# A change to a kernel

A Trainium2 kernel in raw Bass. Each change is traced through the code before it is run; then its result is given, and at the end why.

## The inputs

From the reference program:

~~~python
kernel_name = 'mk_conv_seq_d4_conv_nchw128_r2_38d5db'
~~~

The reference program's inputs, by name, type and shape:

~~~text
x: float32 [32, 64, 56, 56]
L0_conv_w1: float32 [64, 64, 3, 3]
L0_conv_gamma1: float32 [64]
L0_conv_beta1: float32 [64]
L0_conv_w2: float32 [64, 64, 3, 3]
L0_conv_gamma2: float32 [64]
L0_conv_beta2: float32 [64]
L1_conv_ln_g: float32 [64]
L1_conv_ln_b: float32 [64]
L1_conv_in_proj_w: float32 [64, 16]
L1_conv_conv_w: float32 [32, 4]
L1_conv_conv_b: float32 [32]
L1_conv_x_proj_w: float32 [33, 32]
L1_conv_dt_proj_w: float32 [32, 1]
L1_conv_dt_proj_b: float32 [32]
L1_conv_A_log: float32 [32, 16]
L1_conv_D: float32 [32]
L1_conv_out_proj_w: float32 [16, 32]
L2_conv_W1: float32 [32, 4, 64]
L2_conv_b1: float32 [32, 4]
L2_conv_W2: float32 [32, 4, 4, 3, 3]
L2_conv_b2: float32 [32, 4]
L2_conv_W3: float32 [32, 64, 4]
L2_conv_b3: float32 [32, 64]
L3_conv_k_td: float32 [9, 64, 64]
L3_conv_k_dt: float32 [9, 64, 64]
L3_conv_k_lr: float32 [9, 64, 64]
L3_conv_k_rl: float32 [9, 64, 64]
~~~

## The kernel

This version passes the check below. Parts that the changes do not touch are left out, as marked.

~~~python
from contextlib import ExitStack
import concourse.bass as bass
from concourse import mybir
ALU = mybir.AluOpType
ACT = mybir.ActivationFunctionType
F32 = mybir.dt.float32
BF16 = mybir.dt.bfloat16
F32R = mybir.dt.float32r
P = 128
C = 64
HC = 4
GR = 4
DI = 32
NS = 16
H = W = 56
HW = H * W
HALF = W // 2
PIX = H * HALF
KW = 9
KS = 5
PADS = 2
EPS = 1e-5
PE_AT = {0: ["tap0"], 1: ["last3", "tap1"], 2: ["tap2", "tap3"], 3: ["z"], 4: ["project"], 5: ["lnc"], 6: ["bc0"],
         7: ["dt"], 8: ["sum0", "bc1"], 9: ["lnv"], 11: ["sum1"], 14: ["sum2"]}
ACT_AT = {0: ["prescale"], 2: ["cast0"], 4: ["relu"], 5: ["silu", "u", "z", "exp"], 6: ["evacuate", "cast1"], 7: ["lnc"], 8: ["bc0"],
          9: ["dt"], 10: ["dt2", "bc1"], 11: ["lnv"], 15: ["shift"]}
DVE_AT = {3: ["gate"], 14: ["min"]}
POOL_AT = {1: ["add_x"], 2: ["rest0"], 6: ["rest1"], 11: ["delta_log"], 12: ["scale"], 14: ["delta_u"]}
SP_AT = {1: ["copy"], 7: ["part0"], 10: ["part1"], 12: ["part2"], 13: ["store"]}
LEAD = {"du": 3, "decay": 4, "drive": 1, "load": 11}
SLOTS = 16
TASKS = [{"tap0": "u"}.get(n, n) for j in range(16) for n in PE_AT.get(j, ())
         if n[:2] in ("bc", "ln", "z", "dt") or n == "tap0"]
PACK_A = [("conv1", 6 * P), ("conv2", 6 * P), ("halves", P), ("vecs", 5)]
PACK_C = [("gate_in", 2 * P), ("spread_bc", 2 * P), ("reduce_n", 4 * DI), ("skip", P), ("proj_out", C),
          ("residual", 2 * C), ("centre", P), ("average", P), ("vecs", 6)]
PACK_P = [("conv_in", 2 * P), ("taps", 4 * P), ("select_d", 4 * P), ("dt_rows", 2 * P), ("a_log", 16)]
PACK_D = [("w1b1", C + 1), ("w2", 9 * P), ("w3", C), ("ident", C), ("b3", C), ("ones", 1), ("b2", 1)]
PACK_S = [("scan", 4 * KS * P)]
def columns(pack):
    at, out = 0, {}
    for name, n in pack:
        out[name] = (at, at + n)
        at += n
    return out, at
def build(nc, x, pack_a, pack_c, pack_p, pack_d, pack_s, out):
    N = x.shape[0]
    PAIRS = N // 2
    QT = 4
    QR = HALF // QT
    QN = QR * W
    T = 448
    TR = T // W
    KT = HW // T
    ST = 2 * KT
    UN = 4 * GR
    IMG = 8
    GROUPS = N // IMG
    GP = PAIRS // GROUPS
    SPAN = GP * ST
    RB = 8
    NB = H // RB
    BN = RB * HALF
    BLOCKS = NB * IMG
    XIN = 4
# ... lines 66 to 70 left out
    y1 = nc.dram_tensor("y1_pairs", (N, P, PIX), F32, kind="Internal").ap()
    y2 = nc.dram_tensor("y2_nchw", (N, C, H, W), F32, kind="Internal").ap()
    copies = nc.dram_tensor("delta_copy", (2, P, T), F32, kind="Internal").ap()
    x3 = nc.dram_tensor("x3_column_pairs", (N, P, H + 2, HALF + 1), F32, kind="Internal").ap()
    with ExitStack() as ctx:
        def sem(name):
            return ctx.enter_context(nc.semaphore(name))
        def sb(stack, name, shape, dt=F32):
            return stack.enter_context(nc.sbuf_tensor(name, shape, dt))
        ps = ctx.enter_context(nc.psum_tensor("ps", [P, 8, 512], F32))
# ... lines 81 to 89 left out
        with ExitStack() as m:
            R = sb(m, "R", [P, IMG, PIX])
# ... lines 92 to 97 left out
            rest = sb(m, "rest", [P, T])
            dlt = sb(m, "dlt", [P, 2, T])
            xn = sb(m, "xn", [P, 3 + HW])
            wc = sb(m, "wc", [P, ncc])
# ... lines 102 to 108 left out
            xcen = sb(m, "xcen", [P, T])
            dexp = sb(m, "dexp", [P, T])
            drelu = sb(m, "drelu", [P, T])
            dln = sb(m, "dln", [P, T])
            dq = sb(m, "dq", [P, T])
            parts = sb(m, "parts", [P, 3, T], BF16)
            otile = sb(m, "otile", [P, 2, TR, HALF + 1])
# ... lines 116 to 126 left out
                da = sb(states, "da", [P, SLOTS, T])
                hs = sb(states, "hs", [P, UN, T + 1])
            R2 = sb(m, "R2", [P, IMG, PIX])
        phase_done = sem("phase_done")
        pack_in = sem("pack_in")
        wa_in = sem("wa_in")
        def barrier(e, k):
            e.drain().then_inc(phase_done, 1)
            e.wait_ge(phase_done, 5 * k)
        def conv_sems(s):
            return {n: sem(f"{s}_{n}") for n in (
                "weights_ready", "in_loaded0", "in_loaded1", "padded", "high", "split",
                "conv_done", "psum_free",
                "stored0", "stored1", "out_ready", "stat_chain", "stat_mean", "stat_halves",
                "stat_var", "stat_rstd")}
        sa, sbm = conv_sems("a"), conv_sems("b")
        pads_zeroed = sem("pads_zeroed")
        S = {n: sem("c_" + n) for n in (
            "gates", "zeroed", "prep", "wdt_mm", "ready", "ln_loaded", "x_scaled", "x_summed", "x_relu", "centred",
            "squared", "var_copied", "rstd", "scaled", "xn_ready",
            "tmp_done", "u_ready", "sz_ready", "d_abs", "d_relu", "d_exp", "d_ln", "d_w", "d_q",
            "d_s1", "d_s2", "d_min", "delta", "delta_u",
            "cast", "rest", "split", "stacked",
            "dlt_stored", "bc_ready", "du_spread", "exp_done", "dbu_done", "scan_done", "prod_done",
            "y_summed", "y_gated", "out_mm", "out_evac", "out_stored0", "out_stored1")}
        spread_in = [sem(f"c_spread_in{i}") for i in range(SLOTS)]
        D = {n: sem("d_" + n) for n in (
            "gates", "zeroed", "x3_zeroed", "prep_mm", "prep_v", "cv_done", "cv_evac", "mm", "row", "copied")}
        ws_in = [sem(f"d_ws_in{i}") for i in range(2)]
        xin_loaded = [sem(f"d_xin_loaded{i}") for i in range(XIN)]
        img_stored = [sem(f"d_img_stored{i}") for i in range(IMG)]
        def vec_a(i):
            return wa[:, ca["vecs"][0] + i:ca["vecs"][0] + i + 1]
        def vec_c(i):
            return wc[:, cc["vecs"][0] + i:cc["vecs"][0] + i + 1]
        def wps(name, i, n):
            a = cp[name][0] + i * n
            return wp[:, a:a + n]
        def wcs(name, i, n):
            a = cc[name][0] + i * n
            return wc[:, a:a + n]
        SCALE1, SHIFT1, SCALE2, SHIFT2 = 10, 11, 12, 13
        def col(i, n=1):
            return bn[:, i:i + n]
# ... lines 171 to 184 left out
        def split_high(v, s, n, b, ready, count):
            v.wait_ge(ready, count)
            if not isinstance(n, int) or n:
                v.wait_ge(s["conv_done"], n * 4)
            v.tensor_copy(xparts[:, b, 0, :, :], xpad[:, b, :, :]).then_inc(s["high"], 1)
        def split_low(v, s, n, b):
            v.wait_ge(s["high"], n + 1)
            v.tensor_tensor(xparts[:, b, 1, :, :], xpad[:, b, :, :], xparts[:, b, 0, :, :].bitcast(F32), ALU.subtract)\
                .then_inc(s["split"], 1)
        def conv_dve(v, s, ready, i, b, last=False):
            n = i * 2 + b
            for q in range(QT):
                if q == 0 and not last:
                    split_high(v, s, n + 1, 1 - b, *ready(i + b, 1 - b))
                if q == 2 and not last:
                    split_low(v, s, n + 1, 1 - b)
                v.wait_ge(s["conv_done"], n * 4 + (q + 5))
                if q == 0:
                    v.wait_ge(s[f"stored{b}"], i * s["store_steps"] + 16)
                v.tensor_copy(yout[:, b, q * QN:(q + 1) * QN], ps[:, b * QT + q, 0:QN]).then_inc(s["out_ready"], 1)
                v.bn_stats(stats[:, i * 8 + (b * QT + q), :], ps[:, b * QT + q, 0:QN]).then_inc(s["psum_free"], 1)
        def convs_dve(v, s, ready):
            split_high(v, s, 0, 0, *ready(0, 0))
            split_low(v, s, 0, 0)
            with v.Fori(0, PAIRS - 1) as i:
                for b in range(2):
                    conv_dve(v, s, ready, i, b)
            conv_dve(v, s, ready, PAIRS - 1, 0)
            conv_dve(v, s, ready, PAIRS - 1, 1, last=True)
        def batch_stats(v, s, g0, scale, shift):
            n = [0]
            def step(ins):
                n[0] += 1
                ins.then_inc(s["stat_chain"], 1)
                v.wait_ge(s["stat_chain"], n[0])
            v.wait_ge(s["psum_free"], 8 * PAIRS + 8)
            step(v.bn_aggr(col(0, 2), stats[:, :, :]))
            step(v.tensor_copy(col(2), col(0)))
            v.scalar_tensor_tensor(col(3), col(0), col(0), col(1), ALU.mult, ALU.add).then_inc(s["stat_mean"], 1)
            v.wait_ge(s["stat_halves"], 1)
            step(v.tensor_copy(col(4, 2), ps[:, 0, 0:2]))
            step(v.tensor_scalar(col(6), col(4), -1.0, None, ALU.mult))
            v.scalar_tensor_tensor(col(7), col(4), col(6), col(5), ALU.mult, ALU.add).then_inc(s["stat_var"], 1)
            v.wait_ge(s["stat_rstd"], 2)
            step(v.tensor_scalar(col(7), col(7), EPS, -0.5, ALU.add, ALU.mult))
# ... lines 230 to 234 left out
        def rstd_act(a, s):
            a.wait_ge(s["stat_var"], 1)
            a.activation(col(14), col(7), ACT.Ln, bias=vec_a(4)).then_inc(s["stat_rstd"], 1)
            a.wait_ge(s["stat_rstd"], 1)
            a.activation(col(8), col(14), ACT.Exp, scale=-0.5).then_inc(s["stat_rstd"], 1)
        def halves_pe(pe, s):
            pe.wait_ge(s["stat_mean"], 1)
            pe.matmul(ps[:, 0, 0:2], wa[:, ca["halves"][0]:ca["halves"][1]], col(2, 2),
                      start=True, stop=True).then_inc(s["stat_halves"], 1)
        sa["store_steps"], sbm["store_steps"] = 16, 32
        UB = [0, 1, 2, 0, 1, 2, 0, 1, 2, 3, 0, 1, 2, 3]
        assert len(UB) == ST
        BC = ["bc0", "bc1"]
        AHEAD = [(n, k) for k in range(3) for n in ("lnc", "lnv")] + [(n, 0) for n in ["u", "z", "dt"] + BC] + \
            [(n, 1) for n in ("u", "z", "dt")]
        BASE = len(AHEAD)
        AT = {}
# ... lines 252 to 255 left out
        ORDER = list(AT)
        TMP = len(AT)
        assert TMP % 2 == 0
        DU_BANK, SCNN_BANK, TMP_BANK, Y_BANK, O_BANK = 0, 4, 5, 7, 7
# ... lines 260 to 275 left out
            def tmp(self, name):
                i = AT[(self.t, name)]
                return self.p * TMP + (i + BASE), (i + BASE) % 2
            def two_back(self, name):
                i = AT[(self.t, name)] - 2
                t, back = ORDER[i]
                st = Step(self.p, t if i >= 0 else t - ST)
                return back, st.next if back.startswith("bc") else st.ln if back.startswith("ln") else st.far
        class Ahead:
            def __init__(self, k):
                self.k, self.ahead = k, True
                self.par, self.next, self.next_u = 0, 0, 0
                self.far, self.far_s, self.far_k, self.far_u, self.far_xn = k, 0, k, UB[k], k + 1
                self.ln, self.ln_k, self.ln_pair, self.ln_out = k, k, 0, 0
            def tmp(self, name):
                i = AHEAD.index((name, self.k))
                return i, i % 2
            def two_back(self, name):
                i = AHEAD.index((name, self.k)) - 2
                return AHEAD[i] if i >= 0 else None
        def wait_bank(pe, st, name):
# ... lines 297 to 302 left out
            elif back.startswith("ln"):
                pe.wait_ge(S["squared" if back == "lnc" else "var_copied"], n + 1)
            elif back == "z":
                pe.wait_ge(S["sz_ready"], n + 2)
            else:
                pe.wait_ge(S[{"u": "u_ready", "dt": "d_relu"}[back]], n + 1)
        def tmp_pe(pe, st, name, emit):
            n, bank = st.tmp(name)
            wait_bank(pe, st, name)
            emit(ps[:, TMP_BANK + bank, 0:T]).then_inc(S["tmp_done"], 1)
        def conv_tap(pe, st, k):
            n, bank = st.tmp("u")
            if k == 0:
                wait_bank(pe, st, "u")
                pe.wait_ge(S["xn_ready"], st.far_xn)
            a = st.far_k * T + k
            mm = pe.matmul(ps[:, TMP_BANK + bank, 0:T], wtap[:, st.far_s, k, :], xn[:, a:a + T],
                           start=(k == 0), stop=(k == 3))
            if k == 3:
                mm.then_inc(S["tmp_done"], 1)
        def pe_task(pe, st, name):
            if name == "z":
                def emit(o):
                    a = st.far_k * T + 3
                    return pe.matmul(o, wcs("gate_in", st.far_s, P), xn[:, a:a + T], start=True, stop=True)
            elif name == "dt":
                pe.wait_ge(S["u_ready"], st.far + 1)
                def emit(o):
                    return pe.matmul(o, wdt[:, :], u[:, st.far_u, :], start=True, stop=True)
            elif name.startswith("bc"):
                def emit(o):
                    return pe.matmul(o, wcs("spread_bc", int(name[2:]), P), u[:, st.next_u, :], start=True, stop=True)
            elif name == "lnc":
                pe.wait_ge(S["x_relu"], st.ln + 1)
                def emit(o):
                    return pe.matmul(o, wcs("centre", 0, P), xres[:, :], start=True, stop=True)
            else:
                pe.wait_ge(S["squared"], st.ln + 1)
                def emit(o):
                    return pe.matmul(o, wcs("average", 0, P), lnx[:, :], start=True, stop=True)
            tmp_pe(pe, st, name, emit)
        def act_task(a, st, name):
            if name != "dt2":
                n, bank = st.tmp(name)
                src = ps[:, TMP_BANK + bank, 0:T]
                a.wait_ge(S["tmp_done"], n + 1)
            if name == "u":
                if not st.ahead:
                    a.wait_ge(S["y_gated"], st.tile + 2)
                a.activation(u[:, st.far_u, :], src, ACT.Silu, bias=vec_c(2)).then_inc(S["u_ready"], 1)
            elif name == "z":
                a.activation(sz[:, st.far_u, :], src, ACT.Silu).then_inc(S["sz_ready"], 1)
            elif name == "dt":
                if not st.ahead or st.k:
                    a.wait_ge(S["delta"], st.far)
                a.activation(dexp[:, :], src, ACT.Abs, bias=vec_c(3)).then_inc(S["d_abs"], 1)
                a.activation(drelu[:, :], src, ACT.Relu, bias=vec_c(3)).then_inc(S["d_relu"], 1)
                a.wait_ge(S["d_abs"], st.far + 1)
                a.activation(dexp[:, :], dexp[:, :], ACT.Exp, scale=-1.0).then_inc(S["d_exp"], 1)
            elif name == "dt2":
                a.wait_ge(S["d_exp"], st.far + 1)
                a.activation(dln[:, :], dexp[:, :], ACT.Ln, bias=1.0).then_inc(S["d_ln"], 1)
                a.activation(dq[:, :], dexp[:, :], ACT.Identity, bias=1.0).then_inc(S["d_w"], 1)
                a.wait_ge(S["d_w"], st.far + 1)
                a.activation(dq[:, :], dq[:, :], ACT.Identity, bias=vec_c(4)).then_inc(S["d_q"], 1)
            elif name.startswith("bc"):
                if not st.ahead:
                    a.wait_ge(S["prod_done"], st.tile * UN + UN)
                a.copy(bsp[:, st.par, int(name[2:]), :], src).then_inc(S["bc_ready"], 1)
            elif name == "lnc":
                if not (st.ahead and st.k == 0):
                    a.wait_ge(S["xn_ready"], st.ln)
                a.copy(xcen[:, :], src).then_inc(S["centred"], 1)
                a.activation(lnx[:, :], src, ACT.Square).then_inc(S["squared"], 1)
            else:
                a.activation(lny[:, :], src, ACT.Ln, bias=vec_c(5)).then_inc(S["var_copied"], 1)
                a.wait_ge(S["var_copied"], st.ln + 1)
                a.activation(lny[:, :], lny[:, :], ACT.Exp, scale=-0.5).then_inc(S["rstd"], 1)
        def ln_load(sp, st):
            if not (st.ahead and st.k == 0):
                sp.wait_ge(S["scaled"], st.ln)
            a = st.ln_k * T
            for dst, src in ((lnx, x), (lny, y2)):
                v = src.rearrange("(g n) c h w -> g (n c) (h w)", n=2)
                sp.dma_start(dst[:, :], v[st.ln_pair, :, a:a + T]).then_inc(S["ln_loaded"], 16)
        def ln_prescale(a, st):
            a.wait_ge(S["ln_loaded"], (st.ln + 1) * 32)
            a.activation(lny[:, :], lny[:, :], ACT.Identity, bias=col(SHIFT2), scale=col(SCALE2))\
                .then_inc(S["x_scaled"], 1)
        def ln_sum(g, st):
            g.wait_ge(S["x_scaled"], st.ln + 1)
            g.tensor_tensor(lny[:, :], lny[:, :], lnx[:, :], ALU.add).then_inc(S["x_summed"], 1)
        def ln_relu(a, st):
            a.wait_ge(S["x_summed"], st.ln + 1)
            if not (st.ahead and st.k == 0):
                a.wait_ge(S["centred"], st.ln)
            a.activation(xres[:, :], lny[:, :], ACT.Relu).then_inc(S["x_relu"], 1)
        def ln_scale(g, st):
            g.wait_ge(S["rstd"], st.ln + 1)
            g.tensor_tensor(xcen[:, :], xcen[:, :], lny[:, :], ALU.mult).then_inc(S["scaled"], 1)
        def ln_shift(a, st):
            a.wait_ge(S["scaled"], st.ln + 1)
            if not st.ahead:
                a.wait_ge(S["out_mm"], st.ln_out + 2)
            k = st.ln_k * T + 3
            a.activation(xn[:, k:k + T], xcen[:, :], ACT.Identity, bias=vec_c(1), scale=vec_c(0)).then_inc(S["xn_ready"], 1)
        def delta_log(g, st):
            if not (st.ahead and st.k == 0):
                g.wait_ge(S["delta"], st.far)
            g.wait_ge(S["d_q"], st.far + 1)
            g.tensor_tensor(dq[:, :], dexp[:, :], dq[:, :], ALU.subtract).then_inc(S["d_s2"], 1)
            g.wait_ge(S["d_s2"], st.far + 1)
            g.tensor_tensor(dln[:, :], dln[:, :], dq[:, :], ALU.add).then_inc(S["d_s1"], 1)
        def delta_min(v, st):
            v.wait_ge(S["d_s1"], st.far + 1)
            v.tensor_tensor(dln[:, :], dln[:, :], dexp[:, :], ALU.min).then_inc(S["d_min"], 1)
        def delta_times_u(g, st):
            if not (st.ahead and st.k == 0):
                g.wait_ge(S["dlt_stored"], st.far * 16)
                g.sem_inc(S["gates"], 1)
                g.wait_ge(S["split"], st.far)
                g.sem_inc(S["gates"], 1)
            g.wait_ge(S["d_min"], st.far + 1)
            g.tensor_tensor(dlt[:, 0, :], dln[:, :], drelu[:, :], ALU.add).then_inc(S["delta"], 1)
            g.wait_ge(S["delta"], st.far + 1)
            g.sem_inc(S["gates"], 1)
            g.wait_ge(S["u_ready"], st.far + 1)
            g.tensor_tensor(dlt[:, 1, :], dlt[:, 0, :], u[:, st.far_u, :], ALU.mult).then_inc(S["delta_u"], 1)
        def cast_part(a, st, part):
            if part == 0:
                a.wait_ge(S["delta_u"], st.next + 1)
                if not st.ahead:
                    a.wait_ge(S["stacked"], st.next * 192)
                src = dlt[:, 1, :]
            else:
                a.wait_ge(S["rest"], st.next + 1)
                src = rest[:, :]
            a.copy(parts[:, part, :], src).then_inc(S["cast"], 1)
        def rest_of(g, st, part):
            g.wait_ge(S["cast"], st.next * 2 + part + 1)
            if part == 0:
                g.tensor_tensor(rest[:, :], dlt[:, 1, :], parts[:, 0, :], ALU.subtract).then_inc(S["rest"], 1)
            else:
                g.tensor_tensor(parts[:, 2, :], rest[:, :], parts[:, 1, :], ALU.subtract).then_inc(S["split"], 1)
        def stack_part(sp, st, part):
            if not st.ahead and part == 0:
                sp.wait_ge(S["du_spread"], (st.next - 1) * UN + 1)
                sp.sem_inc(S["gates"], 1)
            if part < 2:
                sp.wait_ge(S["cast"], st.next * 2 + (part + 1))
            else:
                sp.wait_ge(S["split"], st.next + 1)
            for grp in range(GR):
                sp.dma_start(stack[DI * part:DI * (part + 1), st.par, grp, :],
                             parts[DI * grp:DI * (grp + 1), part, :]).then_inc(S["stacked"], 16)
        def copy_delta(sp, st):
            if not st.ahead:
                sp.wait_ge(S["exp_done"], st.tile * UN + 2)
                sp.sem_inc(S["gates"], 1)
            sp.wait_ge(S["delta"], st.next + 1)
            sp.dma_start(copies[st.par], dlt[:, 0, :]).then_inc(S["dlt_stored"], 16)
        def load_spread(sp, st, j, first=False):
            b, grp = j // GR, j % GR
            if j == 0:
                sp.wait_ge(S["dlt_stored"], st.tile * 16 + 16)
                sp.sem_inc(S["gates"], 1)
            if not first:
                sp.wait_ge(S["scan_done"], (st.tile - 1) * UN + (j + 9))
            lo = DI * grp + 8 * b
            src = copies[st.t % 2, lo:lo + 8].partition_broadcast(NS)
            sp.dma_start(da[:, j % SLOTS, :], src).then_inc(spread_in[j % SLOTS], 16)
        def unit(st, j):
            return (st, j) if j < UN else (Step(st.p, st.t + 1) if st.t + 1 < ST else Step(st.p + 1, 0), j - UN)
        def spread_du(pe, st, j):
            b, grp = j // GR, j % GR
            if j == 0:
                pe.wait_ge(S["stacked"], (st.tile + 1) * 192)
            pe.wait_ge(S["scan_done"], st.tile * UN + j + 5)
            pe.matmul(ps[:, DU_BANK + j % 4, 0:T], seld[0:96, b, :], stack[:, st.t % 2, grp, :],
                      start=True, stop=True).then_inc(S["du_spread"], 1)
        def decay(a, st, j):
            a.wait_ge(spread_in[j % SLOTS], st.tile * (UN // SLOTS * 16) + (j // SLOTS + 1) * 16)
            a.activation(da[:, j % SLOTS, :], da[:, j % SLOTS, :], ACT.Exp, scale=nega[:, j:j + 1])\
                .then_inc(S["exp_done"], 1)
        def drive(v, st, j):
            n = st.tile * UN + j
            v.wait_ge(S["du_spread"], n + 2)
            if j == 0:
                v.wait_ge(S["bc_ready"], st.tile * 2 + 1)
            du = ps[:, DU_BANK + j % 4, 0:T]
            v.tensor_tensor(du, du, bsp[:, st.t % 2, 0, :], ALU.mult).then_inc(S["dbu_done"], 1)
        def scan(v, st, j):
            n = st.tile * UN + j
            v.wait_ge(S["exp_done"], n + 3)
            v.wait_ge(S["dbu_done"], n + 3)
            if j % GR == 0:
                v.wait_ge(S["y_summed"], st.tile * 4 + (j // GR + 1))
            first = st.t % KT == 0
            v.tensor_tensor_scan(hs[:, j, 1:T + 1], da[:, j % SLOTS, :], ps[:, DU_BANK + j % 4, 0:T],
                                 0.0 if first else hs[:, j, T:T + 1], ALU.mult, ALU.add)\
                .then_inc(S["scan_done"], 1)
        def times_c(g, st, j):
            n = st.tile * UN + j
            g.wait_ge(S["scan_done"], n + 9)
            if j == 0:
                g.wait_ge(S["bc_ready"], st.tile * 2 + 2)
            g.tensor_tensor(hs[:, j, 0:T], hs[:, j, 1:T + 1], bsp[:, st.t % 2, 1, :], ALU.mult)\
                .then_inc(S["prod_done"], 1)
        def sum_states(pe, tile, b, ub=None):
            if b == 0:
                pe.wait_ge(S["y_gated"], tile + 2)
                pe.wait_ge(S["out_evac"], tile * 2 + 3)
                pe.matmul(ps[:, Y_BANK, 0:T], wcs("skip", 0, P), u[:, ub, :], start=True, stop=False)
            for grp in range(GR):
                pe.wait_ge(S["prod_done"], tile * UN + b * GR + grp + 17)
                mm = pe.matmul(ps[DI * grp:DI * (grp + 1), Y_BANK, 0:T], wcs("reduce_n", b, DI),
                               hs[:, b * GR + grp, 0:T], start=False, stop=(b == 3))
            mm.then_inc(S["y_summed"], 1)
        def gate(v, tile, ub):
            v.wait_ge(S["y_summed"], tile * 4 + 8)
            v.wait_ge(S["out_mm"], tile + 2)
            v.wait_ge(S["sz_ready"], tile + 2)
            v.tensor_tensor(yg[:, :], ps[:, Y_BANK, 0:T], sz[:, ub, :], ALU.mult).then_inc(S["y_gated"], 1)
        def project_out(pe, tile, s, k):
            pe.wait_ge(S["y_gated"], tile + 3)
            pe.wait_ge(S["out_evac"], tile * 2 + 3)
            for odd, lo in ((1, 0), (0, C)):
                pe.matmul(ps[lo:lo + C, O_BANK, 0:T // 2], wcs("proj_out", 0, C), yg[:, odd:T:2], start=True, stop=False)
            for odd, lo in ((1, 0), (0, C)):
                mm = pe.matmul(ps[lo:lo + C, O_BANK, 0:T // 2], wcs("residual", s, C),
                               xn[:, 3 + k * T + odd:3 + k * T + T:2], start=False, stop=True)
            mm.then_inc(S["out_mm"], 1)
        def evacuate(a, tile, par, n_before):
            a.wait_ge(S["out_mm"], tile + 3)
            a.wait_ge(S[f"out_stored{par}"], n_before * 16 + 16)
            for half, slot in ((0, 1), (1, 0)):
                src = ps[C * half:C * half + C, O_BANK, 0:T // 2].rearrange("p (r j) -> p r j", j=HALF)
                a.copy(otile[C * half:C * half + C, par, :, slot:slot + HALF], src).then_inc(S["out_evac"], 1)
        def store(sp, tile, par, img, k):
            sp.wait_ge(S["out_evac"], tile * 2 + 5)
            sp.dma_start(x3[img, :, 1 + k * TR:1 + (k + 1) * TR, :], otile[:, par, :, :]).then_inc(S[f"out_stored{par}"], 16)
        def ended(p, t):
            tile = p * ST + (t - 1)
            tt = (t - 1) % ST
            par = tt % 2
            before = p * KT + (t // 2 if par else (t - 1) // 2)
            img = (p * 2 + (N - 1)) % N if t == 0 else p * 2 + tt // KT
            return tile, UB[tt], tt // KT, tt % KT, par, before, img
        TAIL_BANK = 3
        COPIES = 1 + 55 + 28 + 1 + 110
        STEPS = 220
        def direction(m):
            return 0 if m < 56 else 1 if m < 112 else 2 if m < 167 else 3
        def position(m):
            return {0: m, 1: 110 - m, 2: m - 111, 3: 221 - m}[direction(m)]
        def mms_before(m):
            return m - 1 if m < 112 else m - 2
        def last_of(d):
            return 55 * (d + 1)
        def events():
            out = [("block", b) for b in range(IMG + 3)]
            blocks = list(range(IMG + 3, BLOCKS))
            for m in range(1, 222):
                if m == 111:
                    continue
                out.append(("step", m))
                if blocks and m // RB + 1 < NB:
                    out.append(("block", blocks.pop(0)))
                    if blocks and blocks[0] < (m + 1) // RB * IMG + IMG:
                        out.append(("block", blocks.pop(0)))
            return out
        EVENTS = events()
        assert len(EVENTS) == BLOCKS + STEPS
        COST = {"block": 2.24, "step": 1.87}
        LATE = {"dve": 2, "act": 6, "load": -8}
        def slots_of_events():
            first, last, gap = UN + 8, SPAN * UN - 8, 6
            whole = sum(COST[e[0]] for e in EVENTS)
            at, done = {}, 0.0
            for e in EVENTS:
                slot = first + int(done / whole * (last - gap - first)) + (gap if e[0] == "step" and e[1] >= 112 else 0)
                at.setdefault(slot, []).append(e)
                done += COST[e[0]]
            return at
        EV_AT = slots_of_events()
        def events_at(t, j, late):
            return EV_AT.get(t * UN + j - late, ())
        PREVIOUS = dict(zip(EVENTS[1:], EVENTS))
        def bank_free(pe, G, event):
            kind, n = PREVIOUS.get(event, ("step", 0))
            if kind == "block":
                pe.wait_ge(D["cv_evac"], G * BLOCKS + (n + 2))
            else:
                pe.wait_ge(D["row"], G * STEPS + (mms_before(n) + 2 if n else 1))
        def conv_block(pe, G, b, bank=SCNN_BANK):
            if bank == SCNN_BANK:
                bank_free(pe, G, ("block", b))
            pe.wait_ge(xin_loaded[b % XIN], G * (BLOCKS // XIN * 16) + (b // XIN * 16 + 16))
            pe.wait_ge(D["cv_evac"], G * BLOCKS + (b + 1))
            for ky in range(3):
                for ab in range(2):
                    mm = pe.matmul(ps[:, bank, 0:BN], lw[:, ky * 2 + ab, :],
                                   xin[:, b % XIN, ky:ky + RB, ab:ab + HALF],
                                   start=(ky + ab == 0), stop=(ky + ab == 3))
            mm.then_inc(D["cv_done"], 1)
# ... lines 608 to 623 left out
        def block_out(v, G, b, bank=SCNN_BANK, R=R):
            k, i = b // IMG, b % IMG
            v.wait_ge(D["cv_done"], G * BLOCKS + (b + 1 + XIN))
            if k == 0 and bank == SCNN_BANK:
                v.wait_ge(img_stored[i], G * 32 + 32)
            v.tensor_tensor(R[:, i, k * BN:(k + 1) * BN], ps[:, bank, 0:BN],
                            bedge[:, 0 if k == 0 else 2 if k == NB - 1 else 1, :], ALU.add).then_inc(D["cv_evac"], 1)
        def copied_by(m):
            d = direction(m)
            return m - 3 if d == 0 else m // 2 + 27 + m % 2 if d == 1 else 139 if m == 167 else max(m - 30, 85)
        def new_row(v, G, m, R=R):
# ... lines 635 to 644 left out
            v.scalar_tensor_tensor(pv[:, m % 4, :, PADS:PADS + HALF],
                                   ps[:, SCNN_BANK, 0:IMG * HALF].rearrange("p (n j) -> p n j", j=HALF),
                                   0.0, cur, ALU.max, ALU.add).then_inc(D["row"], 1)
        def first_row(a, G, R=R):
            a.wait_ge(D["cv_evac"], G * BLOCKS + (IMG + 1))
            a.wait_ge(D["row"], G * STEPS + 1)
            a.copy(pv[:, 0, :, PADS:PADS + HALF], R[:, :, 0:HALF]).then_inc(D["copied"], 1)
        def keep_row(a, G, m, R=R):
            d, r = direction(m), position(m)
            new = pv[:, m % 4, :, PADS:PADS + HALF]
            if d == 0:
                a.wait_ge(D["row"], G * STEPS + (m + 1))
                a.copy(R[:, :, r * HALF:(r + 1) * HALF], new).then_inc(D["copied"], 1)
            elif d == 1:
                if m % 2:
# ... lines 660 to 669 left out
                if m == 110:
                    a.wait_ge(D["copied"], G * COPIES + (56 + 28 + 1))
                    src = R[:, :, :].rearrange("p n (j w) -> p n j w", w=W)
                    a.copy(pv[:, 3, :, PADS:PADS + HALF], src[:, :, :, 0]).then_inc(D["copied"], 1)
            else:
                a.wait_ge(D["row"], G * STEPS + (mms_before(m) + 2))
                a.wait_ge(D["copied"], G * COPIES + (m - 27 if d == 3 else 86))
                dst = R[:, :, :].rearrange("p n (j w) -> p n j w", w=W)
                a.copy(dst[:, :, :, r:r + 1].rearrange("p n j w -> p n (j w)"), new).then_inc(D["copied"], 1)
        def put_image(a, G, i, half, R=R):
            if i == 0 and half == 0:
                a.wait_ge(D["zeroed"], 2)
                a.wait_ge(D["copied"], G * COPIES + 1)
            image = (G * IMG + (N - 2 * IMG)) % N + i
            rows = out[image].rearrange("c (r two) w -> c r two w", two=2)
            a.dma_start(rows[:, :, 1 - half, :], R[C * half:C * half + C, i, :].rearrange("p (r w) -> p r w", w=W))\
                .then_inc(img_stored[i], 16)
        def load_block(sp, G, b):
            k, i = b // IMG, b % IMG
            if b == 0:
                sp.wait_ge(S["out_stored0"], G * (SPAN // 2 * 16) + 16)
                sp.sem_inc(D["gates"], 1)
                sp.wait_ge(S["out_stored1"], G * (SPAN // 2 * 16) + 32)
                sp.sem_inc(D["gates"], 1)
            sp.wait_ge(D["cv_done"], G * BLOCKS + (b + 1))
            image = (G * IMG + (N - IMG)) % N + i
            sp.dma_start(xin[:, b % XIN, :, :], x3[image, :, k * RB:k * RB + RB + 2, :]).then_inc(xin_loaded[b % XIN], 16)
        def load_taps(sp, G, d):
            sp.wait_ge(D["row"], G * STEPS + (55 * d + 1))
            n = (d + 1) % 4
            sp.dma_start(ws[:, n % 2, :], pack_s[:, n * KS * P:(n + 1) * KS * P]).then_inc(ws_in[n % 2], 16)
        def middle(m):
            return m % 55 == 30 if m < 111 else (m - 1) % 55 == 30
# ... lines 703 to 707 left out
            def load_x(i, b):
                im = i * 2 + b
                rows = x[im].rearrange("c (r two) w -> c r two w", two=2)
                sp.dma_start(xpad[0:C, b, 1:HALF + 1, 1:W + 1], rows[:, :, 1, :]).then_inc(sa[f"in_loaded{b}"], 16)
                sp.dma_start(xpad[C:P, b, 0:HALF, 1:W + 1], rows[:, :, 0, :]).then_inc(sa[f"in_loaded{b}"], 16)
# ... lines 713 to 863 left out
        def _(a):
# ... lines 865 to 869 left out
            def store_y1(i, b):
                a.wait_ge(sa["out_ready"], i * 8 + (b + 1) * QT)
                a.dma_start(y1[i * 2 + b], yout[:, b, :]).then_inc(sa[f"stored{b}"], 16)
# ... lines 873 to 879 left out
            def norm(i, b, first):
                a.wait_ge(sbm[f"in_loaded{b}"], (i + 1) * 16)
                if not first:
                    a.wait_ge(sbm["split"], i * 2 + (b - 1))
                for half, slot in ((0, 1), (1, 0)):
                    o = slice(C * half, C * half + C)
                    a.activation(xpad[o, b, slot:slot + HALF, 1:W + 1],
                                 yin[o, b, :].rearrange("p (r w) -> p r w", w=W), ACT.Relu,
                                 bias=bn[o, SHIFT1:SHIFT1 + 1], scale=bn[o, SCALE1:SCALE1 + 1]).then_inc(sbm["padded"], 1)
            def put(i, b):
                a.wait_ge(sbm["out_ready"], i * 8 + (b + 1) * QT)
                rows = y2[i * 2 + b].rearrange("c (r two) w -> c r two w", two=2)
                for half, odd in ((0, 1), (1, 0)):
                    a.dma_start(rows[:, :, odd, :], yout[C * half:C * half + C, b, :].rearrange("p (r w) -> p r w", w=W))\
                        .then_inc(sbm[f"stored{b}"], 16)
# ... lines 895 to 907 left out
            a.preload_act_table_set("natural_log_exp_and_others")
            a.activation(nega[:, :], wps("a_log", 0, UN), ACT.Exp).then_inc(S["prep"], 1)
            a.wait_ge(S["prep"], 1)
            a.activation(nega[:, :], nega[:, :], ACT.Copy, scale=-1.0).then_inc(S["ready"], 1)
            barrier(a, 3)
            a.wait_ge(S["ready"], 3)
            for k in range(3):
                st = Ahead(k)
                ln_prescale(a, st)
                ln_relu(a, st)
                act_task(a, st, "lnc")
                act_task(a, st, "lnv")
                ln_shift(a, st)
            for k in range(2):
                st = Ahead(k)
                a.preload_act_table_set("silu_and_others")
                act_task(a, st, "u")
                act_task(a, st, "z")
                a.preload_act_table_set("natural_log_exp_and_others")
                act_task(a, st, "dt")
                act_task(a, st, "dt2")
                if k == 0:
                    for name in BC:
                        act_task(a, st, name)
            st = Ahead(0)
            for part in range(2):
                cast_part(a, st, part)
            for j in range(LEAD["decay"]):
                decay(a, Step(0, 0), j)
            with a.Fori(0, GROUPS) as G:
                for tg in range(SPAN):
                    p, t = G * GP + tg // ST, tg % ST
                    st = Step(p, t)
                    tile, ub, s, k, par, before, img = ended(p, t)
                    for j in range(UN):
                        decay(a, *unit(st, j + LEAD["decay"]))
                        for name in ACT_AT.get(j, ()):
                            if name == "silu":
                                a.preload_act_table_set("silu_and_others")
                            elif name == "exp":
                                a.preload_act_table_set("natural_log_exp_and_others")
                            elif name.startswith("cast"):
                                cast_part(a, st, int(name[4]))
                            elif name == "evacuate":
                                evacuate(a, tile, par, before)
                            elif name == "prescale":
                                if st.has_ln:
                                    ln_prescale(a, st)
                            elif name == "relu":
                                if st.has_ln:
                                    ln_relu(a, st)
                            elif name == "shift":
                                if st.has_ln:
                                    ln_shift(a, st)
                            elif st.has_ln or not name.startswith("ln"):
                                act_task(a, st, name)
                        if tg == 0:
                            put_image(a, G, j // 2, j % 2)
                        for kind, n in events_at(tg, j, LATE["act"]):
                            if kind == "step":
                                keep_row(a, G, n)
                            elif n == IMG - 1:
                                first_row(a, G)
            tile, ub, s, k, par, before, img = ended(PAIRS, 0)
            evacuate(a, tile, par, before)
            for i in range(IMG):
                for half in range(2):
# ... lines 975 to 986 left out
        def _(v):
# ... lines 988 to 1012 left out
            def step(ins):
                n[0] += 1
                ins.then_inc(D["prep_v"], 1)
                v.wait_ge(D["prep_v"], n[0])
# ... lines 1017 to 1020 left out
            def tap(part, ky, kx):
                i = ky * 3 + kx
                return ps[part, 2 + i // 5, (i % 5) * C:(i % 5 + 1) * C]
            ident = wd[:, cd["ident"][0]:cd["ident"][1]]
            for ky in range(3):
                for ab, kin, kout, kx in ((0, lo, hi, 0), (0, hi, lo, 0), (0, hi, hi, 1),
                                          (1, lo, lo, 1), (1, lo, hi, 2), (1, hi, lo, 2)):
                    dst = lw[kin, ky * 2 + ab, kout]
                    if (ky, kx) == (1, 1):
                        ins = v.tensor_tensor(dst, tap(kin, ky, kx), ident[kin, :], ALU.add)
                    else:
                        ins = v.tensor_copy(dst, tap(kin, ky, kx))
            step(ins)
            step(v.tensor_copy(bt[:, 0:9], ps[:, 4, 0:9]))
            step(v.tensor_copy(bt[:, 9:10], ps[:, 5, 0:1]))
            step(v.tensor_reduce(bt[:, 10:11], bt[:, 0:10], mybir.AxisListType.X, ALU.add))
            step(v.memset(bmap[:, :, :], 0.0))
            step(v.tensor_scalar(bmap[:, :, :], bmap[:, :, :], bt[:, 10:11], None, ALU.add))
            def drop(part, rows, cols, taps, op):
                for i in taps:
                    ap = bmap[part, rows, cols]
                    step(v.tensor_scalar(ap, ap, bt[part, i:i + 1], None, op))
            every = slice(0, P)
            drop(every, slice(0, 1), slice(0, HALF), (0, 1, 2), ALU.subtract)
            drop(every, slice(H - 1, H), slice(0, HALF), (6, 7, 8), ALU.subtract)
            drop(hi, slice(0, H), slice(0, 1), (0, 3, 6), ALU.subtract)
            drop(lo, slice(0, H), slice(HALF - 1, HALF), (2, 5, 8), ALU.subtract)
            for part, cl, r, i in ((hi, 0, 0, 0), (lo, HALF - 1, 0, 2), (hi, 0, H - 1, 6), (lo, HALF - 1, H - 1, 8)):
                drop(part, slice(r, r + 1), slice(cl, cl + 1), (i,), ALU.add)
            for i, lo_ in enumerate((0, RB, H - RB)):
                step(v.tensor_copy(bedge[:, i, :], bmap[:, lo_:lo_ + RB, :].rearrange("p h j -> p (h j)")))
            v.wait_ge(S["wdt_mm"], 1)
            v.tensor_copy(wdt[:, :], ps[:, 6, 0:P]).then_inc(S["ready"], 1)
            barrier(v, 3)
            v.wait_ge(S["ready"], 3)
            v.sem_inc(D["cv_done"], XIN)
            for name in ("cv_evac", "row", "copied"):
                v.sem_inc(D[name], 1)
            v.sem_inc(S["exp_done"], 2)
            v.sem_inc(S["dbu_done"], 2)
            v.sem_inc(S["scan_done"], 8)
            v.sem_inc(S["prod_done"], 16)
            for name in ("du_spread", "y_gated", "out_mm", "sz_ready", "out_evac"):
                v.sem_inc(S[name], 1)
            for par in range(2):
                v.sem_inc(S[f"out_stored{par}"], 16)
            delta_min(v, Ahead(0))
            delta_min(v, Ahead(1))
            for j in range(LEAD["drive"]):
                drive(v, Step(0, 0), j)
            with v.Fori(0, GROUPS) as G:
                for tg in range(SPAN):
                    p, t = G * GP + tg // ST, tg % ST
                    st = Step(p, t)
                    tile, ub, s, k, par, before, img = ended(p, t)
                    for j in range(UN):
                        drive(v, *unit(st, j + LEAD["drive"]))
                        scan(v, st, j)
                        for name in DVE_AT.get(j, ()):
                            if name == "min":
                                delta_min(v, st)
                            elif name == "gate":
                                gate(v, tile, ub)
                        for kind, n in events_at(tg, j, LATE["dve"]):
                            if kind == "block":
                                block_out(v, G, n)
                            else:
                                new_row(v, G, n)
            tile, ub, s, k, par, before, img = ended(PAIRS, 0)
            gate(v, tile, ub)
            v.wait_ge(D["copied"], GROUPS * COPIES + 1)
            v.wait_ge(S["exp_done"], PAIRS * ST * UN + LEAD["decay"] + 2)
            for j in range(LEAD["load"]):
                v.wait_ge(spread_in[j], (PAIRS * ST + 1) * 16)
            for kind, n in EVENTS:
                if kind == "block":
                    block_out(v, GROUPS, n, bank=TAIL_BANK, R=R2)
                else:
                    new_row(v, GROUPS, n, R=R2)
        @block.gpsimd
        def _(g):
            barrier(g, 1)
            barrier(g, 2)
# ... lines 1104 to 1110 left out
            for k in range(3):
                st = Ahead(k)
                ln_sum(g, st)
                ln_scale(g, st)
            st = Ahead(0)
            delta_log(g, st)
            delta_times_u(g, st)
            for part in range(2):
                rest_of(g, st, part)
            delta_log(g, Ahead(1))
            delta_times_u(g, Ahead(1))
            with g.Fori(0, GROUPS) as G:
                for tg in range(SPAN):
                    p, t = G * GP + tg // ST, tg % ST
                    st = Step(p, t)
                    for j in range(UN):
                        times_c(g, st, j)
                        for name in POOL_AT.get(j, ()):
                            if name == "delta_log":
                                delta_log(g, st)
                            elif name.startswith("rest"):
                                rest_of(g, st, int(name[4]))
                            elif name == "add_x":
                                if st.has_ln:
                                    ln_sum(g, st)
                            elif name == "scale":
                                if st.has_ln:
                                    ln_scale(g, st)
                            else:
                                delta_times_u(g, st)
def pack(np, parts, layout):
    cols, n = columns(layout)
    out = np.zeros((P, n), np.float32)
    for name, a in parts.items():
        lo, hi = cols[name]
        out[:a.shape[0], lo:hi] = a.reshape(a.shape[0], hi - lo)
    return out
def pair_blocks(np, w, rows):
    o = np.zeros((2, C, 3, 2, 2, C), np.float32)
    for ab, kin, kout, ky in ((0, 0, 1, 0), (0, 1, 0, 0), (0, 1, 1, 1), (1, 0, 0, 1), (1, 0, 1, 2), (1, 1, 0, 2)):
        for kx in range(3):
            o[kin, :, kx, ab, kout, :] = w[ky, kx]
    return o.reshape(P, 6 * P)
def scan_blocks(np, k):
    o = np.zeros((2, C, KS, 2, C), np.float32)
    for s in range(KS):
        for kin in range(2):
            for kout in range(2):
                tap = 2 * (s - 2) + (1 - kin) - (1 - kout) + 4
                if 0 <= tap < KW:
                    o[kin, :, s, kout, :] = k[tap]
    return o.reshape(P, KS * P)
def lay_out(np, a):
# ... lines 1164 to 1166 left out
    pa = pack(np, {
        "conv1": pair_blocks(np, c1, 0), "conv2": pair_blocks(np, c2, 0),
        "halves": np.tile(eye / 2, (2, 2)),
# ... lines 1170 to 1220 left out
    pd = pack(np, {
        "w1b1": np.concatenate([a["L2_conv_W1"].reshape(P, C), a["L2_conv_b1"].reshape(P, 1)], 1),
        "w2": w2.reshape(P, 9 * P), "w3": a["L2_conv_W3"].transpose(0, 2, 1).reshape(P, C),
        "ident": np.tile(eye, (2, 1)), "b3": a["L2_conv_b3"], "ones": np.ones((P, 1), np.float32),
# ... lines 1225 to 1228 left out
def kernel(**inputs):
    import numpy as _np
    import concourse.bacc as _bacc
    from concourse import mybir as _mybir
    from concourse.bass_utils import run_bass_kernel_spmd as _run
    nc = _bacc.Bacc("TRN2", target_bir_lowering=False, num_devices=1)
    arrays = lay_out(_np, {k: _np.asarray(v) for k, v in inputs.items()})
    aps = [nc.dram_tensor(f"in_{n}", v.shape, _mybir.dt.float32, kind="ExternalInput").ap() for n, v in arrays.items()]
    out = nc.dram_tensor("out_0", arrays["x"].shape, _mybir.dt.float32, kind="ExternalOutput").ap()
    build(nc, *aps, out)
    r = _run(nc, [{f"in_{n}": v for n, v in arrays.items()}], core_ids=[0])
    return r.results[0]["out_0"]
~~~

## The check

Each version is built for the chip and then run in the instruction-level simulator with its race detector on. The run must end, and the outputs must be finite and agree with the reference within bounds. A version can fail by a data race, a semaphore race, a deadlock, NaN or inf, wrong values, a read of memory that it has not written, or a refusal by the build. The simulator fills memory that was never written with NaN and refuses most reads of bytes that still belong to an earlier tile.

## Change 1, to the kernel above

~~~diff
--- before.py
+++ after.py
@@ -22,11 +22,11 @@
 EPS = 1e-5
 PE_AT = {0: ["tap0"], 1: ["last3", "tap1"], 2: ["tap2", "tap3"], 3: ["z"], 4: ["project"], 5: ["lnc"], 6: ["bc0"],
          7: ["dt"], 8: ["sum0", "bc1"], 9: ["lnv"], 11: ["sum1"], 14: ["sum2"]}
-ACT_AT = {0: ["prescale"], 2: ["cast0"], 4: ["relu"], 5: ["silu", "u", "z", "exp"], 6: ["evacuate", "cast1"], 7: ["lnc"], 8: ["bc0"],
-          9: ["dt"], 10: ["dt2", "bc1"], 11: ["lnv"], 15: ["shift"]}
-DVE_AT = {3: ["gate"], 14: ["min"]}
-POOL_AT = {1: ["add_x"], 2: ["rest0"], 6: ["rest1"], 11: ["delta_log"], 12: ["scale"], 14: ["delta_u"]}
-SP_AT = {1: ["copy"], 7: ["part0"], 10: ["part1"], 12: ["part2"], 13: ["store"]}
+ACT_AT = {0: ["prescale"], 4: ["relu", "cast0"], 5: ["silu", "u", "z", "exp"], 6: ["evacuate"], 7: ["lnc", "cast1"], 8: ["bc0"],
+          9: ["dt"], 10: ["dt2", "bc1"], 11: ["lnv"], 15: ["shift", "clip"]}
+DVE_AT = {3: ["gate"]}
+POOL_AT = {1: ["add_x"], 4: ["rest0"], 7: ["rest1"], 10: ["delta_log"], 12: ["scale"], 15: ["delta_u"]}
+SP_AT = {2: ["copy"], 8: ["part0"], 11: ["part1"], 13: ["part2"], 14: ["store"]}
 LEAD = {"du": 3, "decay": 4, "drive": 1, "load": 11}
 SLOTS = 16
 TASKS = [{"tap0": "u"}.get(n, n) for j in range(16) for n in PE_AT.get(j, ())
@@ -145,7 +145,7 @@
             "gates", "zeroed", "prep", "wdt_mm", "ready", "ln_loaded", "x_scaled", "x_summed", "x_relu", "centred",
             "squared", "var_copied", "rstd", "scaled", "xn_ready",
             "tmp_done", "u_ready", "sz_ready", "d_abs", "d_relu", "d_exp", "d_ln", "d_w", "d_q",
-            "d_s1", "d_s2", "d_min", "delta", "delta_u",
+            "d_s1", "d_s2", "d_gap", "d_clip", "d_min", "delta", "delta_u",
             "cast", "rest", "split", "stacked",
             "dlt_stored", "bc_ready", "du_spread", "exp_done", "dbu_done", "scan_done", "prod_done",
             "y_summed", "y_gated", "out_mm", "out_evac", "out_stored0", "out_stored1")}
@@ -413,17 +413,21 @@
             g.tensor_tensor(dq[:, :], dexp[:, :], dq[:, :], ALU.subtract).then_inc(S["d_s2"], 1)
             g.wait_ge(S["d_s2"], st.far + 1)
             g.tensor_tensor(dln[:, :], dln[:, :], dq[:, :], ALU.add).then_inc(S["d_s1"], 1)
-        def delta_min(v, st):
-            v.wait_ge(S["d_s1"], st.far + 1)
-            v.tensor_tensor(dln[:, :], dln[:, :], dexp[:, :], ALU.min).then_inc(S["d_min"], 1)
+            g.wait_ge(S["d_s1"], st.far + 1)
+            g.tensor_tensor(dq[:, :], dexp[:, :], dln[:, :], ALU.subtract).then_inc(S["d_gap"], 1)
+        def delta_clip(a, st):
+            a.wait_ge(S["d_gap"], st.far + 1)
+            a.activation(dq[:, :], dq[:, :], ACT.Relu).then_inc(S["d_clip"], 1)
         def delta_times_u(g, st):
             if not (st.ahead and st.k == 0):
                 g.wait_ge(S["dlt_stored"], st.far * 16)
                 g.sem_inc(S["gates"], 1)
                 g.wait_ge(S["split"], st.far)
                 g.sem_inc(S["gates"], 1)
+            g.wait_ge(S["d_clip"], st.far + 1)
+            g.tensor_tensor(dexp[:, :], dexp[:, :], dq[:, :], ALU.subtract).then_inc(S["d_min"], 1)
             g.wait_ge(S["d_min"], st.far + 1)
-            g.tensor_tensor(dlt[:, 0, :], dln[:, :], drelu[:, :], ALU.add).then_inc(S["delta"], 1)
+            g.tensor_tensor(dlt[:, 0, :], dexp[:, :], drelu[:, :], ALU.add).then_inc(S["delta"], 1)
             g.wait_ge(S["delta"], st.far + 1)
             g.sem_inc(S["gates"], 1)
             g.wait_ge(S["u_ready"], st.far + 1)
@@ -926,6 +930,7 @@
                 a.preload_act_table_set("natural_log_exp_and_others")
                 act_task(a, st, "dt")
                 act_task(a, st, "dt2")
+                delta_clip(a, st)
                 if k == 0:
                     for name in BC:
                         act_task(a, st, name)
@@ -950,6 +955,8 @@
                                 cast_part(a, st, int(name[4]))
                             elif name == "evacuate":
                                 evacuate(a, tile, par, before)
+                            elif name == "clip":
+                                delta_clip(a, st)
                             elif name == "prescale":
                                 if st.has_ln:
                                     ln_prescale(a, st)
@@ -1064,8 +1071,6 @@
                 v.sem_inc(S[name], 1)
             for par in range(2):
                 v.sem_inc(S[f"out_stored{par}"], 16)
-            delta_min(v, Ahead(0))
-            delta_min(v, Ahead(1))
             for j in range(LEAD["drive"]):
                 drive(v, Step(0, 0), j)
             with v.Fori(0, GROUPS) as G:
@@ -1077,9 +1082,7 @@
                         drive(v, *unit(st, j + LEAD["drive"]))
                         scan(v, st, j)
                         for name in DVE_AT.get(j, ()):
-                            if name == "min":
-                                delta_min(v, st)
-                            elif name == "gate":
+                            if name == "gate":
                                 gate(v, tile, ub)
                         for kind, n in events_at(tg, j, LATE["dve"]):
                             if kind == "block":
~~~

### Trace

1. The diff, hunk by hunk.
- Schedule tables: ACT cast0 moves 2 to 4 and cast1 6 to 7 (after lnc), and "clip" joins 15 after shift. DVE loses "min". POOL rest0 moves 2 to 4, rest1 6 to 7, delta_log 11 to 10, delta_u 14 to 15. SP copy, the three parts and store each move one slot later.
- Two semaphores are added, `d_gap` and `d_clip`.
- `delta_min` (DVE, on dln) is removed. `delta_log` gains a third Pool op, dq = dexp - dln. `delta_clip` is new on ScalarE: Relu on dq in place. `delta_times_u` gains dexp = dexp - dq, and its delta add reads dexp instead of dln.
- ACT prologue: `delta_clip(a, st)` follows dt2 in each of the two `Ahead` trips.
- ACT loop: the "clip" branch. DVE: two prologue calls and the loop branch go. The Pool prologue has no hunk.

2. Arithmetic. The old value was min(dln, dexp) + drelu. The new one is dexp - relu(dexp - dln) + drelu. If dln < dexp the relu passes the gap and the result is dln up to rounding; otherwise it is dexp. Rounding is at the fp32 level of dexp, which is at most 1. No source of wrong values appears here.

3. Operand legality. dq, dexp, dln and drelu are `[P, T]` fp32 SBUF tensors. Pool touches no PSUM. Relu is already issued in `act_task` "dt" under the natural_log_exp set, and the Trainium skill (ScalarE: Activation LUTs) says relu appears in every set. Two words of name are added and no memory, so no space sum is needed.

4. Do the new writes of dexp and dq race with ScalarE in the steady loop? The loop's Pool op on dq waits `d_s1`, which orders the preceding read of dq by Pool, and `d_q` was awaited earlier. The Relu waits `d_gap`. The Pool write of dexp waits `d_clip`. The ScalarE reads of dexp in dt2 come before `d_q` on a strict FIFO queue. The next Abs into dexp waits `a.wait_ge(S["delta"], st.far)`, and delta follows `d_min`, which follows `d_clip`. The same chain covers dln, drelu and dq, so these close.

5. Are the moved loop tasks in a workable order? By the prologue, Ahead handles dt tiles 0 and 1, so the loop's far appears to be tile + 2 and next tile + 1 (the Step constructor lines are left out). For tile 0: ACT cast0 at 4 needs delta_u 2, made in the prologue; Pool rest0 at 4 needs cast 3; ACT cast1 at 7 needs rest 2; Pool rest1 at 7 needs cast 4; SP part2 at 13 needs split 2. Pool delta_log at 10 needs d_q from ACT 10. ACT clip at 15 needs d_gap from Pool 10. Pool delta_u at 15 needs that clip. Tile 1 ACT dt at 9 needs delta 3, from Pool 15 of tile 0. A middle or last tile shifts all these counts alike. No cycle shows in the loop among the printed waits.

6. WAR on the staging buffers. `cast0` still waits `S["stacked"] >= next * 192`, so parts is free; `delta_times_u` waits dlt_stored and split before writing dlt. SP copy at slot 2 still precedes the first next-tile load at slot 5 (LEAD 11), if the SP loop issues loads with that lead; its lines are left out.

7. The prologue by hand, ScalarE queue. After the three ln trips, k = 0 issues u, z, dt, dt2, then `delta_clip` with `a.wait_ge(S["d_gap"], 1)`, then bc0 and bc1. Trip k = 1 issues u, z, dt (with `delta >= 1`), dt2, then `delta_clip` with `a.wait_ge(S["d_gap"], 2)`. Only after that loop ends does `for part in range(2): cast_part(a, st, part)` run for Ahead(0).

8. The prologue by hand, Pool queue. `delta_log(g, st)` for Ahead(0) waits d_q 1, gives d_s2, d_s1 and d_gap = 1. `delta_times_u` for Ahead(0) waits d_clip 1, gives d_min, delta = 1, delta_u = 1. Then `rest_of(g, st, 0)` waits `S["cast"] >= 0 * 2 + 0 + 1 = 1`. Only after both rest_of calls comes `delta_log(g, Ahead(1))`, whose last op brings d_gap to 2.

9. Does trip k = 0 close? ACT clip(0) needs d_gap 1, which Pool gives after d_q 1, already issued ahead on ACT. Pool goes on with d_clip 1. ACT dt of k = 1 gets delta 1. That trip closes.

10. Does trip k = 1 close? ACT finishes dt2 of k = 1, so d_q reaches 2, and halts at `d_gap >= 2`. Pool stands at `cast >= 1`. The first increment of cast is the `then_inc(S["cast"], 1)` in `cast_part(a, Ahead(0), 0)`, which sits behind the halted clip on the same queue. The second increment of d_gap sits behind the halted rest_of on Pool. Each waits on the other.

11. Could anything else supply those counts? The printed DVE list of `sem_inc` names cv_done, cv_evac, row, copied, exp_done, dbu_done, scan_done, prod_done, du_spread, y_gated, out_mm, sz_ready, out_evac and out_stored; neither cast nor d_gap is among them. d_gap is new, and the diff adds only one increment of it, in `delta_log`. A pre-raised cast would break the exact count `next * 2 + part + 1` of `rest_of`, since rest_of(0) would then read parts before it is written. ScalarE's queue is strict FIFO per the Trainium skill (TensorE: Matmul & The Clock Gate), so cast cannot pass the clip.

12. Why did the earlier order escape this? The k = 1 minimum sat on VectorE: `delta_min(v, Ahead(1))` blocked only DVE while ACT went on to cast_part. That let Pool pass rest_of and reach delta_log(Ahead(1)). The move to ScalarE, ahead of the casts, takes that freedom away.

13. Weighing. Data paths, operands and the steady schedule show no fault in the printed lines. The prologue cycle of steps 7 to 11 is certain on every schedule and is met before the main loop begins: ACT at d_gap 2, Pool at cast 1, then SP, PE and DVE starve behind them. The forecast is a run that never ends.

Verdict before the run: it deadlocks (chance of passing: 2 in 100).

### Result

The version deadlocked.

~~~text
DeadlockException: Deadlock detected!
simulate(): machine quiescent with 14 timeline(s) still parked — deadlock:
  Core 0: ACT waits for PL, PL waits for ACT.
  The program has branches, so an instruction said to be still to come may never run.
  Core 0: ACT is stuck at I-21468 (Activation, kernel.py:420): c_d_gap (Sem162) is 1 and must be >= 2. PL I-40217 (TensorTensor, kernel.py:417) would add 1, but comes 5 instructions after I-40208, where PL is stuck; 56 more instructions would add to it.
  Core 0: PL is stuck 
~~~

## Trying a fix

Step 10 found this fault: ACT's `delta_clip` of trip k = 1 holds c_d_gap 1 and needs 2, and PL's `delta_log(g, Ahead(1))` is still behind `rest_of`. The message is cut before PL's wait. That `delta_log` needs no cast, so it can come first.

~~~diff
--- before.py
+++ after.py
@@ -1119,7 +1119,7 @@
             delta_log(g, st)
             delta_times_u(g, st)
+            delta_log(g, Ahead(1))
             for part in range(2):
                 rest_of(g, st, part)
-            delta_log(g, Ahead(1))
             delta_times_u(g, Ahead(1))
             with g.Fori(0, GROUPS) as G:
~~~

Pool reaches `delta_log(g, Ahead(1))` after delta 1, and ACT raises `d_q` to 2 without a cast, so `d_gap` 2 releases the clip and then both casts. The moved operations write only dq and dln, which `rest_of` does not touch; every count stays. `delta_times_u` of Ahead(1) still follows `split`. The remaining risk is a second fault in the shifted steady schedule or the left-out SP and PE lines, judged small. Chance of passing: 88 in 100.

The patched version passed the check.

The run confirms that the prologue ends and that the moved slots pass the check; the patched version was not run on a chip. The patch cures the fault: Pool gives the second `d_gap` before it needs a cast, with no wait added. By the printed lines, ScalarE's prologue is another place to mend: with `delta_clip` of `Ahead(1)` issued after both `cast_part` calls, Pool could pass `rest_of` and give `d_gap` 2.

## Why change 1 failed

The deciding rule comes from the code: an increment must not stand behind a wait that depends on it. The Trainium skill gives ScalarE and Pool strict FIFO queues, so a chip would hang too (not run). Before the change, the second minimum waited on VectorE, a third queue that held none of the casts.

The trace in hindsight. The forecast was right. Step 10 decided it, joining the two queue orders of steps 7 and 8. The result confirms the ACT side exactly, with the missing increment 5 instructions past Pool's halt; Pool's semaphore is read from the code. Step 5 guessed the far and next counts, since the `Step` constructor is left out, and step 6 rested on the left-out SP loop. The patched version keeps the moved slots and passes, so the simulator found no steady-loop cycle or race in them; that says nothing about a chip.

To carry over. When a step moves from one engine to another, recheck the software-pipeline prologue apart from the loop. List what the receiving queue still has to issue behind the new wait, and whether the producer needs any of it first.
